# A change to a kernel

A Trainium2 kernel in raw Bass. Each change is traced through the code before it is run; then its result is given, and at the end why.

## The kernel

This version passes the check below.

~~~python
from contextlib import ExitStack
import concourse.bass as bass
from concourse import mybir
F32 = mybir.dt.float32
F32R = mybir.dt.float32r
U8 = mybir.dt.uint8
ALU = mybir.AluOpType
ACT = mybir.ActivationFunctionType
P = 128
LN_EPS = 1e-5
FLT_MAX = 3.4028234663852886e38
def wait(eng, sem, value):
    if isinstance(value, int) and value <= 0:
        return
    eng.wait_ge(sem, value)
def build_block(nc, x, attn_bias, cond, attn_mask, key_padding, w_qkv, b_qkv, w_proj, b_proj,
                w_ss1, b_ss1, w_ss2, b_ss2, w_mlp1, b_mlp1, w_mlp2, b_mlp2, out):
    B, S, H = x.shape
    NH = 16
    D = H // NH
    DFF = w_mlp1.shape[1]
    TT = S // P
    CT = H // P
    FT = DFF // P
    PAIRS = NH // 2
    GROUPS = NH // 4
    UNITS = PAIRS * 2
    ROWS = 96
    Q_LO, Q_HI, K_HI, K_LO = range(4)
    HALF = NH // 2
    SCALE = float(D) ** -0.5
    assert (S, H, D, TT, CT, FT) == (256, 256, 16, 2, 2, 8)
    parts = nc.dram_tensor("qk_parts", (B, 2, 4, HALF, D, S), F32, kind="Internal").ap()
    with ExitStack() as ctx:
        def sb(name, shape, dt=F32):
            return ctx.enter_context(nc.sbuf_tensor(name, shape, dt))
        def bank(name):
            return ctx.enter_context(nc.psum_tensor(name, [P, 2, S], F32))
        def sem(name):
            return ctx.enter_context(nc.semaphore(name))
        tokens = sb("tokens", [P, B, TT, H])
        wqkv_hi = sb("wqkv_hi", [P, CT, 3 * H], F32R)
        wqkv_lo = sb("wqkv_lo", [P, CT, 3 * H], F32R)
        wproj_hi = sb("wproj_hi", [P, CT, H], F32R)
        wproj_lo = sb("wproj_lo", [P, CT, H], F32R)
        w1_hi = sb("w1_hi", [P, CT, DFF], F32R)
        w1_lo = sb("w1_lo", [P, CT, DFF], F32R)
        w2_hi = sb("w2_hi", [P, FT, H], F32R)
        w2_lo = sb("w2_lo", [P, FT, H], F32R)
        ident = sb("ident", [P, P])
        mod = sb("mod", [P, 8, B])
        bias_cols = sb("bias_cols", [P, 20])
        b_qk_col, b_ss_col, b_1_col = bias_cols[:, 0:4], bias_cols[:, 4:12], bias_cols[:, 12:20]
        b_v_row = sb("b_v_row", [P, H])
        b_proj_row = sb("b_proj_row", [P, H])
        b_2_row = sb("b_2_row", [P, H])
        pad_keys = sb("pad_keys", [P, B, S], U8)
        base_bias = sb("base_bias", [P, TT, S])
        bias = sb("bias", [P, TT, S])
        ln_st = sb("ln_st", [P, TT, 6])
        ln_mv = sb("ln_mv", [P, TT, 2])
        ln_ve = sb("ln_ve", [P, TT])
        ln_rs = sb("ln_rs", [P, TT])
        minus_half = sb("minus_half", [P, TT])
        xhat = sb("xhat", [P, TT, H])
        hT = sb("hT", [P, CT, S])
        hT_hi = sb("hT_hi", [P, CT, S], F32R)
        hT_lo = sb("hT_lo", [P, CT, S], F32R)
        qk = sb("qk", [P, 4, CT, S], F32R)
        stack_mem = sb("stack", [P, 2, 2, HALF, S], F32R)
        stack = stack_mem[0:ROWS]
        v_next = sb("v_next", [P, TT, H])
        v_ones = sb("v_ones", [P, TT, NH, 32])
        shifted = sb("shifted", [P, 8, 2, S])
        row_max = sb("row_max", [P, UNITS, 2])
        probs_t = sb("probs_t", [P, 8, 2, S])
        attn_t = sb("attn_t", [P, GROUPS, S])
        inv_sum = sb("inv_sum", [P, TT, NH])
        attn = sb("attn", [P, TT, NH, D])
        attnT_hi = sb("attnT_hi", [P, CT, S], F32R)
        attnT_lo = sb("attnT_lo", [P, CT, S], F32R)
        gelu = shifted[:, 0:4].rearrange("p a b c -> p (a b) c")
        gelu_hi = sb("gelu_hi", [P, FT, S], F32R)
        gelu_lo = sb("gelu_lo", [P, FT, S], F32R)
        last_gelu_hi, last_gelu_lo = stack_mem[:, 0, 0], stack_mem[:, 0, 1]
        result = sb("result", [P, TT, H])
        bias_rows = attn_t[0:20, 3, 0:P]
        cnd = attn_t[0:B, 0]
        sigmoid_den = sb("sigmoid_den", [P, CT, B])
        sigmoid = sb("sigmoid", [P, CT, B])
        siluT = sb("siluT", [P, CT, B])
        w1_raw = probs_t[:, 0:4].rearrange("p a b c -> p (a b c)").rearrange("p (t n) -> p t n", t=CT)
        w2_raw = result[:]
        wss_raw = shifted[:, 0:4].rearrange("p a b c -> p (a b c)").rearrange("p (l t n) -> p l t n", l=2, t=CT)
        wqkv_raw = shifted[:, 4:7].rearrange("p a b c -> p (a b c)").rearrange("p (t n) -> p t n", t=CT)
        wproj_raw = shifted[:, 7].rearrange("p b c -> p (b c)").rearrange("p (t n) -> p t n", t=CT)
        scores_ps = [bank("scores_ps0"), bank("scores_ps1")]
        trans_ps = [bank("trans_ps0"), bank("trans_ps1")]
        attn_ps = [bank("attn_ps0"), bank("attn_ps1")]
        job_x = bank("job_x")
        job_y = bank("job_y")
        ld_cond, ld_wss1, ld_wss2, ld_qkv, ld_proj, ld_w1, ld_w2 = (sem(n) for n in (
            "ld_cond", "ld_wss1", "ld_wss2", "ld_qkv", "ld_proj", "ld_w1", "ld_w2"))
        ld_rows, ld_cols, ld_bias, x_loaded = (sem(n) for n in (
            "ld_rows", "ld_cols", "ld_bias", "x_loaded"))
        cols_transposed, cols_ready = sem("cols_transposed"), sem("cols_ready")
        stack_zeroed, half_ready = sem("stack_zeroed"), sem("half_ready")
        ident_zero, ident_ready, consts_ready = sem("ident_zero"), sem("ident_ready"), sem("consts_ready")
        cond_exp, cond_chain = sem("cond_exp"), sem("cond_chain")
        cond_transposed, siluT_ready, mod_products, mod_sum, mod_ready = (sem(n) for n in (
            "cond_transposed", "siluT_ready", "mod_products", "mod_sum", "mod_ready"))
        wq_scaled, wqkv_rounded, wqkv_split = sem("wq_scaled"), sem("wqkv_rounded"), sem("wqkv_split")
        w_rounded, w_split = sem("w_rounded"), sem("w_split")
        base_ready, bias_ready, bq_scaled = sem("base_ready"), sem("bias_ready"), sem("bq_scaled")
        ln_stats, ln_moments, ln_var_eps, ln_rstd, xhat_ready = (sem(n) for n in (
            "ln_stats", "ln_moments", "ln_var_eps", "ln_rstd", "xhat_ready"))
        x_transposed, h_modulated, h_rounded, h_split = (sem(n) for n in (
            "x_transposed", "h_modulated", "h_rounded", "h_split"))
        first_products, q_products, k_products, v_products = sem("first_products"), sem("q_products"), sem("k_products"), sem("v_products")
        q_rounded, k_rounded, q_split, k_split = (sem(n) for n in (
            "q_rounded", "k_rounded", "q_split", "k_split"))
        v_evacuated, v_installed = sem("v_evacuated"), sem("v_installed")
        stack_loaded = [sem(f"stack_loaded{j}") for j in range(2)]
        parts_saved = [sem(f"parts_saved{j}") for j in range(2)]
        scores_ready, maxed, shift_done, transposed, exp_done, attended = (sem(n) for n in (
            "scores_ready", "maxed", "shift_done", "transposed", "exp_done", "attended"))
        attn_evacuated, o_transposed, sums_inverted, normalized = (sem(n) for n in (
            "attn_evacuated", "o_transposed", "sums_inverted", "normalized"))
        n_transposed, n_rounded, n_split = sem("n_transposed"), sem("n_rounded"), sem("n_split")
        proj_products, x_biased, x1_ready, x1_biased = (sem(n) for n in (
            "proj_products", "x_biased", "x1_ready", "x1_biased"))
        up_products, gelu_ready, gelu_rounded, gelu_split = (sem(n) for n in (
            "up_products", "gelu_ready", "gelu_rounded", "gelu_split"))
        down_products, result_ready, stored = sem("down_products"), sem("result_ready"), sem("stored")
        block = ctx.enter_context(nc.Block())
        @block.sync
        def _(sp):
            x_view = x.rearrange("b (t p) c -> p b t c", p=P)
            out_view = out.rearrange("b (t p) c -> p b t c", p=P)
            def load_x(b):
                wait(sp, x_loaded, 16 * b)
                sp.nop(nofuse=True)
                sp.dma_start(tokens[:, bass.ds(b, 1)], x_view[:, bass.ds(b, 1)]).then_inc(x_loaded, 16)
            load_x(0)
            sp.dma_start(wss_raw[:, 0], w_ss1.rearrange("(t p) n -> p t n", p=P)).then_inc(ld_wss1, 16)
            sp.dma_start(wqkv_raw, w_qkv.rearrange("(t p) n -> p t n", p=P)).then_inc(ld_qkv, 16)
            load_x(1)
            sp.dma_start(w1_raw, w_mlp1.rearrange("(t p) n -> p t n", p=P)).then_inc(ld_w1, 16)
            for t in range(TT):
                sp.dma_start(base_bias[:, t], attn_bias[t * P:(t + 1) * P, :]).then_inc(ld_bias, 16)
                sp.dma_start(bias[:, t], attn_mask[t * P:(t + 1) * P, :]).then_inc(ld_bias, 16)
            sp.dma_start(wproj_raw, w_proj.rearrange("(t p) n -> p t n", p=P)).then_inc(ld_proj, 16)
            load_x(2)
            def load_w2(n):
                if n:
                    sp.wait_ge(w_split, 3 + n)
                sp.dma_start(w2_raw, w_mlp2.rearrange("(t p) n -> p t n", p=P)[:, 2 * n:2 * n + 2]).then_inc(ld_w2, 16)
            load_w2(0)
            def save_parts(b, x0, j):
                sp.dma_start(parts[bass.ds(b, 1), j, x0:x0 + 2].rearrange("o x h d n -> (h d) (o x) n"),
                             qk[:, x0:x0 + 2, j].bitcast(F32)).then_inc(parts_saved[j], 16)
            def load_stack(b, first=False):
                for j in range(2):
                    sp.wait_ge(parts_saved[j], 32 * b + 32)
                    sp.nop(nofuse=True)
                    if not first:
                        sp.wait_ge(scores_ready, UNITS * (b - 1) + HALF * (j + 1))
                    sp.nop(nofuse=True)
                    for r, sides, x0, n in ((0, slice(0, 2), Q_HI, 2), (1, slice(0, 1), Q_HI, 1), (1, slice(1, 2), K_LO, 1),
                                            (2, slice(0, 1), Q_LO, 1), (2, slice(1, 2), K_HI, 1)):
                        src = parts[bass.ds(b, 1), j, x0:x0 + n].rearrange("o x h d n -> d (o x h) n")
                        sp.dma_start(stack[r * D:(r + 1) * D, j, sides].rearrange("d s h n -> d (s h) n").bitcast(F32),
                                     src).then_inc(stack_loaded[j], 16)
            def next_stack(b):
                for x0, split in ((Q_LO, q_split), (K_HI, k_split)):
                    sp.wait_ge(split, 2 * b + 2)
                    sp.nop(nofuse=True)
                    for j in range(2):
                        save_parts(b, x0, j)
                load_stack(b)
            for j in range(2):
                sp.wait_ge(q_split, j + 1)
                save_parts(0, Q_LO, j)
                sp.wait_ge(k_split, j + 1)
                save_parts(0, K_HI, j)
            sp.wait_ge(stack_zeroed, 1)
            load_stack(0, first=True)
            load_x(3)
            next_stack(1)
            load_w2(1)
            with sp.Fori(1, B - 3) as b:
                next_stack(b + 1)
                load_x(b + 3)
            load_w2(2)
            next_stack(B - 2)
            next_stack(B - 1)
            load_w2(3)
            with sp.Fori(0, B) as c:
                sp.wait_ge(result_ready, c + 1)
                sp.nop(nofuse=True)
                sp.dma_start(out_view[:, bass.ds(c, 1)], result[:].rearrange("p (o t) c -> p o t c", o=1)).then_inc(stored, 16)
                sp.wait_ge(stored, 16 * c + 16)
                sp.nop(nofuse=True)
        @block.gpsimd
        def _(pool):
            pool.memset(ident[:], 0.0).then_inc(ident_zero, 1)
            pool.wait_ge(ident_zero, 1)
            pool.affine_select(out=ident[:], in_=ident[:], compare_op=ALU.not_equal, fill=1.0, base=0,
                               pattern=[[-1, P]], channel_multiplier=1).then_inc(ident_ready, 1)
            pool.memset(minus_half[:], -0.5).then_inc(half_ready, 1)
            pool.wait_ge(half_ready, 1)
            def rstd(i):
                pool.wait_ge(ln_var_eps, i + 1)
                wait(pool, xhat_ready, 2 * i)
                pool.tensor_tensor(ln_rs[:], ln_ve[:], minus_half[:], ALU.pow).then_inc(ln_rstd, 1)
            def add_b_proj(b):
                pool.wait_ge(xhat_ready, 2 * b + 2)
                xb = tokens[:, bass.ds(b, 1)].rearrange("p o t c -> p (o t) c")
                pool.tensor_tensor(xb, xb, b_proj_row[:].unsqueeze(1).to_broadcast([P, TT, H]),
                                   ALU.add).then_inc(x_biased, 1)
            def shift_unit(b, u):
                pool.wait_ge(maxed, 2 * (UNITS * b + u) + 2)
                s = shifted[:, u % 8]
                pool.tensor_tensor(s, s, row_max[:, u, :].unsqueeze(2).to_broadcast([P, 2, S]),
                                   ALU.subtract).then_inc(shift_done, 1)
            rstd(0)
            pool.memset(stack.bitcast(F32), 0.0).then_inc(stack_zeroed, 1)
            def split_weights(n, raw, hi, lo):
                pool.wait_ge(w_rounded, n + 1)
                pool.tensor_tensor(lo, raw, hi.bitcast(F32), ALU.subtract).then_inc(w_split, 1)
            split_weights(0, w1_raw[:, 0], w1_hi[:, 0], w1_lo[:, 0])
            rstd(1)
            split_weights(1, w1_raw[:, 1], w1_hi[:, 1], w1_lo[:, 1])
            split_weights(2, wproj_raw, wproj_hi[:], wproj_lo[:])
            pool.wait_ge(ld_cols, 16 * 4)
            add_b_proj(0)
            add_b_proj(1)
            def add_b_2(c):
                pool.wait_ge(xhat_ready, 2 * (B + c) + 2)
                xb = tokens[:, bass.ds(c, 1)].rearrange("p o t c -> p (o t) c")
                pool.tensor_tensor(xb, xb, b_2_row[:].unsqueeze(1).to_broadcast([P, TT, H]),
                                   ALU.add).then_inc(x1_biased, 1)
            def batch(b, chunk=None, w2_part=None):
                for u in range(UNITS):
                    shift_unit(b, u)
                    if u == 13 and w2_part is not None:
                        f = slice(2 * w2_part, 2 * w2_part + 2)
                        split_weights(3 + w2_part, w2_raw, w2_hi[:, f], w2_lo[:, f])
                    if u == 3:
                        rstd(b + 2)
                    if u == 9:
                        add_b_proj(b + 2) if chunk is None else add_b_2(chunk)
            batch(0, w2_part=0)
            batch(1, w2_part=1)
            with pool.Fori(2, B - 2) as b:
                batch(b)
            batch(B - 2, chunk=0, w2_part=2)
            batch(B - 1, chunk=1, w2_part=3)
            with pool.Fori(2, B) as c:
                rstd(B + c)
                add_b_2(c)
        @block.scalar
        def _(act):
            act.dma_start(cnd, cond).then_inc(ld_cond, 16)
            for r0, n, src in ((0, 4, b_qkv[0:2 * H]), (4, 4, b_ss1), (8, 4, b_ss2), (12, FT, b_mlp1)):
                act.dma_start(bias_rows[r0:r0 + n], src.rearrange("(t p) -> t p", p=P)).then_inc(ld_rows, 16)
            act.wait_ge(cond_transposed, 1)
            act.activation(sigmoid_den[:], job_x[:, :, 0:B], ACT.Exp, scale=-1.0).then_inc(cond_exp, 1)
            act.dma_start(wss_raw[:, 1], w_ss2.rearrange("(t p) n -> p t n", p=P)).then_inc(ld_wss2, 16)
            for row, src in ((b_v_row, b_qkv[2 * H:3 * H]), (b_proj_row, b_proj), (b_2_row, b_mlp2)):
                act.dma_start(row[:], src.rearrange("(o n) -> o n", o=1).to_broadcast([P, H])).then_inc(ld_cols, 16)
            act.dma_start(pad_keys[:], key_padding.rearrange("(o b) n -> o b n", o=1).to_broadcast([P, B, S])).then_inc(ld_cols, 16)
            def modulate(i, b, layer):
                act.wait_ge(x_transposed, i + 1)
                wait(act, h_split, i)
                for t in range(CT):
                    act.activation(hT[:, t], job_y[:, t], ACT.Identity,
                                   scale=mod[:, 4 * layer + t, bass.ds(b, 1)],
                                   bias=mod[:, 4 * layer + CT + t, bass.ds(b, 1)]).then_inc(h_modulated, 1)
            def round_q(b):
                act.wait_ge(q_products, b + 1)
                for t in range(CT):
                    wait(act, parts_saved[t], 32 * b)
                    act.activation(qk[:, Q_HI, t], job_x[:, t], ACT.Identity,
                                   bias=b_qk_col[:, t:t + 1]).then_inc(q_rounded, 1)
            def round_k(b):
                act.wait_ge(k_products, b + 1)
                for t in range(CT):
                    wait(act, parts_saved[t], 32 * b)
                    act.activation(qk[:, K_HI, t], job_y[:, t], ACT.Identity,
                                   bias=b_qk_col[:, CT + t:CT + t + 1]).then_inc(k_rounded, 1)
            def exp_unit(b, p, kt):
                n = UNITS * b + 2 * p + kt
                act.wait_ge(transposed, n + 1)
                if kt == 0:
                    wait(act, attended, GROUPS * b + p // 2 - 1)
                act.activation(probs_t[:, 2 * (p % 4) + kt], trans_ps[kt][:], ACT.Exp).then_inc(exp_done, 1)
            def evacuate_attn(b, j):
                act.wait_ge(attended, GROUPS * b + 2 * j + 2)
                wait(act, o_transposed, 2 * b)
                act.activation(attn_t[:, 2 * j:2 * j + 2], attn_ps[j][:], ACT.Copy).then_inc(attn_evacuated, 1)
            def round_attn(b):
                act.wait_ge(n_transposed, b + 1)
                wait(act, proj_products, b)
                act.activation(attnT_hi[:], job_x[:], ACT.Copy).then_inc(n_rounded, 1)
            act.wait_ge(mod_ready, 1)
            act.wait_ge(bq_scaled, 1)
            def round_weights(raw, hi):
                act.activation(hi, raw, ACT.Copy).then_inc(w_rounded, 1)
            modulate(0, 0, 0)
            act.wait_ge(ld_w1, 16)
            for t in range(CT):
                round_weights(w1_raw[:, t], w1_hi[:, t])
            for t in range(CT):
                act.wait_ge(*((q_products, 1) if t == CT - 1 else (first_products, 1)))
                act.activation(qk[:, Q_HI, t], scores_ps[t][:, 0], ACT.Identity,
                               bias=b_qk_col[:, t:t + 1]).then_inc(q_rounded, 1)
                act.wait_ge(*((k_products, 1) if t == CT - 1 else (first_products, 2)))
                act.activation(qk[:, K_HI, t], trans_ps[t][:, 0], ACT.Identity,
                               bias=b_qk_col[:, CT + t:CT + t + 1]).then_inc(k_rounded, 1)
            modulate(1, 1, 0)
            act.wait_ge(ld_proj, 16)
            round_weights(wproj_raw, wproj_hi[:])
            round_q(1)
            round_k(1)
            act.wait_ge(w_split, 2)
            def gelu_part(c, j):
                act.wait_ge(up_products, 4 * c + j + 1)
                wait(act, gelu_split, 4 * (c - 1) + j + 1)
                ps = (scores_ps + trans_ps)[j]
                for k in range(2):
                    act.activation(gelu[:, 2 * j + k], ps[:, k], ACT.Gelu,
                                   bias=b_1_col[:, 2 * j + k:2 * j + k + 1]).then_inc(gelu_ready, 1)
            def batch(b, prev=True, cur=True, nxt=True, nxt2=True, chunk=None, qk=True, w2_part=None):
                for s in range(PAIRS):
                    for kt in range(2):
                        if s >= 3 and cur:
                            exp_unit(b, s - 3, kt)
                        if s < 3 and prev:
                            exp_unit(b - 1, s + 5, kt)
                    if s == 0 and nxt and qk:
                        round_q(b + 1)
                    if s == 1 and nxt and qk:
                        round_k(b + 1)
                    if s == 3 and prev:
                        evacuate_attn(b - 1, 1)
                    if s == 3 and not cur:
                        gelu_part(0, 0)
                        gelu_part(0, 1)
                        gelu_part(0, 2)
                    if s == 3 and nxt2:
                        modulate(b + 2, b + 2, 0)
                    if s == 3 and chunk is not None:
                        modulate(B + chunk, chunk, 1)
                    if s == 5 and prev:
                        round_attn(b - 1)
                    if s == 7 and cur:
                        evacuate_attn(b, 0)
                    if s == 6 and w2_part is not None:
                        act.wait_ge(ld_w2, 16 * (w2_part + 1))
                        round_weights(w2_raw, w2_hi[:, 2 * w2_part:2 * w2_part + 2])
            batch(0, prev=False, qk=False, w2_part=0)
            batch(1, w2_part=1)
            with act.Fori(2, B - 2) as b:
                batch(b)
            batch(B - 2, nxt2=False, chunk=0, w2_part=2)
            batch(B - 1, nxt=False, nxt2=False, chunk=1, w2_part=3)
            batch(B, cur=False, nxt=False, nxt2=False)
            gelu_part(0, 3)
            modulate(B + 2, 2, 1)
            for j in range(4):
                gelu_part(1, j)
            modulate(B + 3, 3, 1)
            with act.Fori(2, B - 2) as c:
                for j in range(4):
                    gelu_part(c, j)
                modulate(B + c + 2, c + 2, 1)
            for c in range(B - 2, B):
                for j in range(4):
                    gelu_part(c, j)
        @block.vector
        def _(dve):
            dve.memset(v_ones[:], 1.0).then_inc(consts_ready, 1)
            def tokens_of(b):
                return tokens[:, bass.ds(b, 1)].rearrange("p o t c -> p (o t) c")
            def ln_moments_of(i, b):
                for t in range(TT):
                    dve.bn_stats(ln_st[:, t], tokens_of(b)[:, t]).then_inc(ln_stats, 1)
                dve.wait_ge(ln_stats, 2 * i + 2)
                dve.nop(nofuse=True)
                for t in range(TT):
                    dve.bn_aggr(ln_mv[:, t], ln_st[:, t]).then_inc(ln_moments, 1)
                dve.wait_ge(ln_moments, 2 * i + 2)
                dve.tensor_scalar(ln_ve[:], ln_mv[:, :, 1], LN_EPS, None, ALU.add).then_inc(ln_var_eps, 1)
            def ln_normalize(i, b):
                dve.wait_ge(ln_rstd, i + 1)
                wait(dve, x_transposed, i)
                for t in range(TT):
                    dve.tensor_scalar(xhat[:, t], tokens_of(b)[:, t], ln_mv[:, t, 0:1], ln_rs[:, t:t + 1],
                                      ALU.subtract, ALU.mult).then_inc(xhat_ready, 1)
            def split_h(i):
                dve.wait_ge(h_modulated, 2 * i + 2)
                dve.tensor_copy(hT_hi[:], hT[:]).then_inc(h_rounded, 1)
                dve.wait_ge(h_rounded, i + 1)
                dve.tensor_tensor(hT_lo[:], hT[:], hT_hi[:].bitcast(F32), ALU.subtract).then_inc(h_split, 1)
            dve.wait_ge(x_loaded, 16)
            ln_moments_of(0, 0)
            ln_normalize(0, 0)
            dve.wait_ge(cond_exp, 1)
            dve.tensor_scalar(sigmoid_den[:], sigmoid_den[:], 1.0, None, ALU.add).then_inc(cond_chain, 1)
            dve.wait_ge(cond_chain, 1)
            dve.reciprocal(sigmoid[:], sigmoid_den[:]).then_inc(cond_chain, 1)
            dve.wait_ge(cond_chain, 2)
            dve.tensor_tensor(siluT[:], job_x[:, :, 0:B], sigmoid[:], ALU.mult).then_inc(siluT_ready, 1)
            dve.wait_ge(cols_transposed, 1)
            dve.tensor_copy(bias_cols[:], attn_ps[1][:, 0, 0:20]).then_inc(cols_ready, 1)
            dve.wait_ge(cols_ready, 1)
            dve.tensor_scalar(bias_cols[:, 0:2], bias_cols[:, 0:2], SCALE, None, ALU.mult).then_inc(bq_scaled, 1)
            dve.wait_ge(ld_qkv, 16)
            dve.tensor_scalar(wqkv_raw[:, :, 0:H], wqkv_raw[:, :, 0:H], SCALE, None, ALU.mult).then_inc(wq_scaled, 1)
            dve.wait_ge(wq_scaled, 1)
            dve.tensor_copy(wqkv_hi[:], wqkv_raw).then_inc(wqkv_rounded, 1)
            dve.wait_ge(wqkv_rounded, 1)
            dve.tensor_tensor(wqkv_lo[:], wqkv_raw, wqkv_hi[:].bitcast(F32), ALU.subtract).then_inc(wqkv_split, 1)
            def add_mod_bias(layer):
                dve.wait_ge(mod_products, layer + 1)
                m = slice(4 * layer, 4 * layer + 4)
                dve.tensor_tensor(mod[:, m], attn_ps[0][:, layer, 0:4 * B].rearrange("p (m b) -> p m b", b=B),
                                  b_ss_col[:, m].unsqueeze(2).to_broadcast([P, 4, B]), ALU.add).then_inc(mod_sum, 1)
                dve.wait_ge(mod_sum, layer + 1)
                scales = mod[:, 4 * layer:4 * layer + CT]
                dve.tensor_scalar(scales, scales, 1.0, None, ALU.add).then_inc(mod_ready, 1)
            add_mod_bias(0)
            split_h(0)
            dve.wait_ge(x_loaded, 32)
            ln_moments_of(1, 1)
            def make_bias(b):
                wait(dve, maxed, 2 * UNITS * b)
                pad = pad_keys[:, bass.ds(b, 1)].to_broadcast([P, TT, S])
                dve.scalar_tensor_tensor(bias[:], pad, -FLT_MAX, base_bias[:], ALU.mult, ALU.add).then_inc(bias_ready, 1)
            def split_qk(b, hi, lo, ps, cols, rounded, split):
                dve.wait_ge(rounded, 2 * b + 2)
                for t in range(CT):
                    dve.scalar_tensor_tensor(qk[:, lo, t], ps[:, t], cols[:, t:t + 1],
                                             qk[:, hi, t].bitcast(F32), ALU.add, ALU.subtract).then_inc(split, 1)
            def split_q(b):
                split_qk(b, Q_HI, Q_LO, job_x, b_qk_col[:, 0:CT], q_rounded, q_split)
            def split_k(b):
                split_qk(b, K_HI, K_LO, job_y, b_qk_col[:, CT:2 * CT], k_rounded, k_split)
            def evacuate_v(b):
                dve.wait_ge(v_products, b + 1)
                wait(dve, v_installed, b)
                dve.tensor_tensor(v_next[:], job_x[:], b_v_row[:].unsqueeze(1).to_broadcast([P, TT, H]),
                                  ALU.add).then_inc(v_evacuated, 1)
            def install_v(b):
                dve.wait_ge(v_evacuated, b + 1)
                wait(dve, attended, GROUPS * b)
                dve.tensor_copy(v_ones[:, :, :, 0:D], v_next[:].rearrange("p t (h d) -> p t h d", d=D)).then_inc(v_installed, 1)
            def bias_and_max(b, u):
                n = UNITS * b + u
                p, qt = u // 2, u % 2
                dve.wait_ge(scores_ready, n + 1)
                if qt == 0:
                    wait(dve, transposed, n - 6)
                dve.nop(nofuse=True)
                for k in range(2):
                    dve.tensor_tensor_reduce(out=shifted[:, u % 8, k], in0=scores_ps[qt][:, k], in1=bias[:, qt],
                                             scale=1.0, scalar=-FLT_MAX, op0=ALU.add, op1=ALU.max,
                                             accum_out=row_max[:, u, k:k + 1]).then_inc(maxed, 1)
            def normalize(b, qt):
                ps = (job_x, job_y)[qt][:].rearrange("p a b -> p (a b)").rearrange("p (h e) -> p h e", e=32)
                dve.wait_ge(o_transposed, 2 * b + qt + 1)
                dve.reciprocal(inv_sum[:, qt], ps[:, :, D]).then_inc(sums_inverted, 1)
                dve.wait_ge(sums_inverted, 2 * b + qt + 1)
                wait(dve, n_transposed, b)
                dve.tensor_tensor(attn[:, qt], ps[:, :, 0:D], inv_sum[:, qt].unsqueeze(2).to_broadcast([P, NH, D]),
                                  ALU.mult).then_inc(normalized, 1)
            def split_attn(b):
                dve.wait_ge(n_rounded, b + 1)
                dve.tensor_tensor(attnT_lo[:], job_x[:], attnT_hi[:].bitcast(F32), ALU.subtract).then_inc(n_split, 1)
            def first_residual(b):
                dve.wait_ge(proj_products, b + 1)
                dve.wait_ge(x_biased, b + 1)
                xb = tokens[:, bass.ds(b, 1)].rearrange("p o t c -> p (o t) c")
                dve.tensor_tensor(xb, job_y[:], xb, ALU.add).then_inc(x1_ready, 1)
            def split_first(t, hi, lo, ps, col, rounded, split):
                dve.wait_ge(rounded, t + 1)
                dve.scalar_tensor_tensor(qk[:, lo, t], ps, col, qk[:, hi, t].bitcast(F32),
                                         ALU.add, ALU.subtract).then_inc(split, 1)
            def split_first_q(t):
                split_first(t, Q_HI, Q_LO, scores_ps[t][:, 0], b_qk_col[:, t:t + 1], q_rounded, q_split)
            def split_first_k(t):
                split_first(t, K_HI, K_LO, trans_ps[t][:, 0], b_qk_col[:, CT + t:CT + t + 1], k_rounded, k_split)
            split_first_q(0)
            dve.wait_ge(ld_bias, 16 * 4)
            dve.tensor_tensor(base_bias[:], bias[:], base_bias[:], ALU.add).then_inc(base_ready, 1)
            split_first_k(0)
            ln_normalize(1, 1)
            split_first_q(1)
            dve.wait_ge(ld_cols, 16 * 4)
            dve.wait_ge(base_ready, 1)
            make_bias(0)
            split_first_k(1)
            evacuate_v(0)
            dve.wait_ge(v_products, 1)
            split_h(1)
            add_mod_bias(1)
            split_q(1)
            dve.wait_ge(w_split, 3)
            dve.wait_ge(bias_ready, 1)
            def split_h2(c):
                wait(dve, up_products, 4 * c)
                split_h(B + c)
            def split_gelu(c, j, g_hi, g_lo):
                dve.wait_ge(gelu_ready, 8 * c + 2 * j + 2)
                if j == 0 and g_hi is gelu_hi:
                    wait(dve, down_products, c)
                part = slice(2 * j, 2 * j + 2)
                dve.tensor_copy(g_hi[:, part], gelu[:, part]).then_inc(gelu_rounded, 1)
                dve.wait_ge(gelu_rounded, 4 * c + j + 1)
                dve.tensor_tensor(g_lo[:, part], gelu[:, part], g_hi[:, part].bitcast(F32),
                                  ALU.subtract).then_inc(gelu_split, 1)
            def batch(b, prev=True, cur=True, nxt=True, nxt2=True, chunk=None, qk=True):
                for s in range(PAIRS):
                    if cur:
                        bias_and_max(b, 2 * s)
                        bias_and_max(b, 2 * s + 1)
                    if s == 0 and not qk:
                        split_k(b + 1)
                    if s == 0 and nxt2:
                        dve.wait_ge(x_loaded, 16 * (b + 3))
                        ln_moments_of(b + 2, b + 2)
                    if s == 0 and chunk is not None:
                        dve.wait_ge(x1_ready, chunk + 1)
                        ln_moments_of(B + chunk, chunk)
                    if s == 1 and nxt and qk:
                        split_q(b + 1)
                    if s == 2 and nxt and qk:
                        split_k(b + 1)
                    if s == 2 and nxt2:
                        ln_normalize(b + 2, b + 2)
                    if s == 2 and chunk is not None:
                        ln_normalize(B + chunk, chunk)
                    if s == 3 and cur:
                        install_v(b)
                    if s == 3 and nxt:
                        evacuate_v(b + 1)
                    if s == 4 and prev:
                        normalize(b - 1, 0)
                        normalize(b - 1, 1)
                    if s == 5 and nxt2:
                        dve.wait_ge(v_products, b + 2)
                        split_h(b + 2)
                    if s == 5 and chunk == 0:
                        dve.wait_ge(v_products, B)
                        split_h(B)
                    if s == 2 and not cur:
                        ln_moments_of(B + 2, 2)
                        ln_normalize(B + 2, 2)
                    if s == 5 and not cur:
                        split_h2(1)
                    if s == 6 and prev:
                        split_attn(b - 1)
                    if s == 6 and not cur:
                        for j in range(4):
                            split_gelu(0, j, gelu_hi, gelu_lo)
                    if s == 7 and nxt:
                        make_bias(b + 1)
                    if s == 7 and prev:
                        first_residual(b - 1)
                    if s == 7 and nxt:
                        dve.wait_ge(bias_ready, b + 2)
            batch(0, prev=False, qk=False)
            batch(1)
            with dve.Fori(2, B - 2) as b:
                batch(b)
            batch(B - 2, nxt2=False, chunk=0)
            batch(B - 1, nxt=False, nxt2=False, chunk=1)
            batch(B, cur=False, nxt=False, nxt2=False)
            def second_residual(c):
                dve.wait_ge(down_products, c + 1)
                dve.wait_ge(x1_biased, c + 1)
                wait(dve, stored, 16 * c)
                xb = tokens[:, bass.ds(c, 1)].rearrange("p o t c -> p (o t) c")
                dve.tensor_tensor(result[:], attn_ps[0][:], xb, ALU.add).then_inc(result_ready, 1)
            def mlp_chunk(c, nxt=True, nxt2=True):
                if nxt2:
                    ln_moments_of(B + c + 2, c + 2)
                if nxt:
                    split_h2(c + 1)
                if nxt2:
                    ln_normalize(B + c + 2, c + 2)
                if nxt:
                    second_residual(c - 1)
                for j in range(4):
                    split_gelu(c, j, gelu_hi if nxt else last_gelu_hi, gelu_lo if nxt else last_gelu_lo)
                if not nxt:
                    second_residual(c - 1)
            mlp_chunk(1)
            with dve.Fori(2, B - 2) as c:
                mlp_chunk(c)
            mlp_chunk(B - 2, nxt2=False)
            mlp_chunk(B - 1, nxt=False, nxt2=False)
            second_residual(B - 1)
        @block.tensor
        def _(pe):
            def products(out, terms):
                last = None
                for n, (l_hi, l_lo, r_hi, r_lo) in enumerate(terms):
                    pe.matmul(out, l_hi, r_hi, start=(n == 0), stop=False)
                    pe.matmul(out, l_hi, r_lo, start=False, stop=False)
                    last = pe.matmul(out, l_lo, r_hi, start=False, stop=(n == len(terms) - 1))
                return last
            def transpose_x(i):
                pe.wait_ge(xhat_ready, 2 * i + 2)
                for t in range(TT):
                    for c in range(CT):
                        last = pe.transpose(job_y[:, c, t * P:(t + 1) * P], xhat[:, t, c * P:(c + 1) * P], ident[:])
                last.then_inc(x_transposed, 1)
            def qk_tiles(b, side, ps, done):
                for t in range(2):
                    cols = slice((2 * side + t) * P, (2 * side + t + 1) * P)
                    last = products(ps[:, t], [(wqkv_hi[:, c, cols], wqkv_lo[:, c, cols], hT_hi[:, c], hT_lo[:, c])
                                               for c in range(CT)])
                last.then_inc(done, 1)
            def q_tiles(b):
                pe.wait_ge(h_split, b + 1)
                wait(pe, v_evacuated, b)
                qk_tiles(b, 0, job_x, q_products)
            def k_tiles(b):
                pe.wait_ge(h_modulated, 2 * b + 2)
                qk_tiles(b, 1, job_y, k_products)
            def v_tiles(b):
                pe.wait_ge(q_split, 2 * b + 2)
                for t in range(TT):
                    rows = slice(t * P, (t + 1) * P)
                    last = products(job_x[:, t], [(hT_hi[:, c, rows], hT_lo[:, c, rows], wqkv_hi[:, c, 2 * H:3 * H],
                                                   wqkv_lo[:, c, 2 * H:3 * H]) for c in range(CT)])
                last.then_inc(v_products, 1)
            def scores(b, p, qt):
                n = UNITS * b + 2 * p + qt
                if qt == 0 and p % 4 == 0:
                    pe.wait_ge(stack_loaded[p // 4], 16 * 5 * (b + 1))
                wait(pe, maxed, 2 * (n - 1))
                for k in range(2):
                    h = 2 * p + k
                    last = pe.matmul(scores_ps[qt][:, k], stack[:, h // HALF, 0, h % HALF, qt * P:(qt + 1) * P],
                                     stack[:, h // HALF, 1, h % HALF],
                                     start=True, stop=True)
                last.then_inc(scores_ready, 1)
            def transpose_scores(b, p, kt):
                n = UNITS * b + 2 * p + kt
                if kt == 0:
                    pe.wait_ge(shift_done, n + 2)
                wait(pe, exp_done, n - 1)
                for k in range(2):
                    for qt in range(TT):
                        last = pe.transpose(trans_ps[kt][:, k, qt * P:(qt + 1) * P],
                                            shifted[:, 2 * (p % 4) + qt, k, kt * P:(kt + 1) * P], ident[:])
                last.then_inc(transposed, 1)
            def attend(b, g):
                pe.wait_ge(exp_done, UNITS * b + 4 * g + 4)
                if g == 0:
                    pe.wait_ge(v_installed, b + 1)
                if g % 2 == 0:
                    wait(pe, attn_evacuated, 2 * b - 1 + g // 2)
                for kt in range(2):
                    for k in range(4):
                        h = 4 * g + k
                        last = pe.matmul(attn_ps[g // 2][32 * k:32 * k + 32, g % 2], v_ones[:, kt, h, :],
                                         probs_t[:, 2 * ((h // 2) % 4) + kt, h % 2], start=(kt == 0), stop=(kt == 1),
                                         tile_position=(0, 32 * k))
                last.then_inc(attended, 1)
            def transpose_o(b, qt):
                if qt == 0:
                    pe.wait_ge(attn_evacuated, 2 * b + 2)
                    wait(pe, n_split, b)
                    wait(pe, x1_ready, b)
                for g in range(GROUPS):
                    last = pe.transpose((job_x, job_y)[qt][:, g // 2, (g % 2) * P:(g % 2 + 1) * P],
                                        attn_t[:, g, qt * P:(qt + 1) * P], ident[:])
                last.then_inc(o_transposed, 1)
            def transpose_attn(b):
                pe.wait_ge(normalized, 2 * b + 2)
                for t in range(TT):
                    for c in range(CT):
                        src = attn[:, t].rearrange("p h d -> p (h d)")[:, c * P:(c + 1) * P]
                        last = pe.transpose(job_x[:, c, t * P:(t + 1) * P], src, ident[:])
                last.then_inc(n_transposed, 1)
            def project(b):
                pe.wait_ge(n_split, b + 1)
                for t in range(TT):
                    rows = slice(t * P, (t + 1) * P)
                    last = products(job_y[:, t], [(attnT_hi[:, c, rows], attnT_lo[:, c, rows], wproj_hi[:, c],
                                                   wproj_lo[:, c]) for c in range(CT)])
                last.then_inc(proj_products, 1)
            pe.wait_ge(ident_ready, 1)
            pe.wait_ge(ld_cond, 16)
            for c in range(CT):
                last = pe.transpose(job_x[:, c, 0:B], cnd[:, c * P:(c + 1) * P], ident[0:B, 0:B])
            last.then_inc(cond_transposed, 1)
            transpose_x(0)
            pe.wait_ge(siluT_ready, 1)
            pe.wait_ge(ld_rows, 16 * 4)
            pe.transpose(attn_ps[1][:, 0, 0:20], bias_rows, ident[0:20, 0:20]).then_inc(cols_transposed, 1)
            def modulation(layer, loaded):
                pe.wait_ge(loaded, 16)
                for m in range(4):
                    for c in range(CT):
                        last = pe.matmul(attn_ps[0][:, layer, m * B:(m + 1) * B], wss_raw[:, layer, c, m * P:(m + 1) * P],
                                         siluT[:, c], start=(c == 0), stop=(c == CT - 1))
                last.then_inc(mod_products, 1)
            modulation(0, ld_wss1)
            pe.wait_ge(wqkv_split, 1)
            pe.wait_ge(h_split, 1)
            for t in range(CT):
                for side, ps, done in ((0, scores_ps, q_products), (1, trans_ps, k_products)):
                    cols = slice((2 * side + t) * P, (2 * side + t + 1) * P)
                    products(ps[t][:, 0], [(wqkv_hi[:, c, cols], wqkv_lo[:, c, cols], hT_hi[:, c], hT_lo[:, c])
                                           for c in range(CT)]).then_inc(
                        done if t == CT - 1 else first_products, 1)
            transpose_x(1)
            v_tiles(0)
            modulation(1, ld_wss2)
            q_tiles(1)
            k_tiles(1)
            pe.wait_ge(k_split, 2)
            pe.wait_ge(mod_sum, 2)
            pe.wait_ge(consts_ready, 1)
            pe.wait_ge(w_split, 3)
            up_ps = scores_ps + trans_ps
            def mlp_up_part(c, j):
                if j == 0:
                    pe.wait_ge(h_split, B + c + 1)
                wait(pe, gelu_ready, 8 * (c - 1) + 2 * j + 2)
                for k in range(2):
                    cols = slice((2 * j + k) * P, (2 * j + k + 1) * P)
                    last = products(up_ps[j][:, k], [(w1_hi[:, t, cols], w1_lo[:, t, cols], hT_hi[:, t], hT_lo[:, t])
                                                     for t in range(CT)])
                last.then_inc(up_products, 1)
            def batch(b, prev=True, cur=True, nxt=True, nxt2=True, chunk=None, qk=True):
                for s in range(PAIRS):
                    for half in range(2):
                        if cur:
                            scores(b, s, half)
                        if s >= 3 and cur:
                            transpose_scores(b, s - 3, half)
                        if s < 3 and prev:
                            transpose_scores(b - 1, s + 5, half)
                    if s == 1 and prev:
                        attend(b - 1, 2)
                    if s == 3 and prev:
                        attend(b - 1, 3)
                    if s == 5 and cur:
                        attend(b, 0)
                    if s == 7 and cur:
                        attend(b, 1)
                    if s == 0 and nxt and qk:
                        q_tiles(b + 1)
                    if s == 1 and nxt and qk:
                        k_tiles(b + 1)
                    if s == (2 if qk else 0) and nxt:
                        v_tiles(b + 1)
                    if s == 3 and nxt2:
                        pe.wait_ge(k_split, 2 * b + 4)
                        transpose_x(b + 2)
                    if s == 3 and chunk is not None:
                        if nxt:
                            pe.wait_ge(k_split, 2 * b + 4)
                        transpose_x(B + chunk)
                    if s == 4 and prev:
                        if nxt:
                            pe.wait_ge(v_evacuated, b + 2)
                        if nxt2 or chunk is not None:
                            pe.wait_ge(h_modulated, 2 * b + 6)
                        transpose_o(b - 1, 0)
                        transpose_o(b - 1, 1)
                    if s == 5 and prev:
                        transpose_attn(b - 1)
                    if s == 7 and prev:
                        project(b - 1)
                    if not cur:
                        if s == 0:
                            pe.wait_ge(maxed, 2 * UNITS * B)
                            mlp_up_part(0, 0)
                        if s == 1:
                            mlp_up_part(0, 1)
                        if s == 3:
                            pe.wait_ge(exp_done, UNITS * B)
                            mlp_up_part(0, 2)
                        if s == 4:
                            mlp_up_part(0, 3)
                        if s == 6:
                            mlp_up_part(1, 0)
            batch(0, prev=False, qk=False)
            batch(1)
            with pe.Fori(2, B - 2) as b:
                batch(b)
            batch(B - 2, nxt2=False, chunk=0)
            batch(B - 1, nxt=False, nxt2=False, chunk=1)
            batch(B, cur=False, nxt=False, nxt2=False)
            def mlp_up(c):
                for j in range(4):
                    mlp_up_part(c, j)
            def mlp_down(c, g_hi, g_lo):
                wait(pe, result_ready, c)
                for t in range(TT):
                    rows = slice(t * P, (t + 1) * P)
                    if t == 0:
                        pe.wait_ge(gelu_split, 4 * c + 4)
                    last = products(attn_ps[0][:, t], [(g_hi[:, f, rows], g_lo[:, f, rows], w2_hi[:, f], w2_lo[:, f])
                                                       for f in range(FT)])
                last.then_inc(down_products, 1)
            def transpose_x2(c):
                wait(pe, h_modulated, 2 * (B + c))
                transpose_x(B + c)
            for j in range(1, 4):
                mlp_up_part(1, j)
            pe.wait_ge(x1_ready, B)
            transpose_x2(2)
            pe.wait_ge(w_split, 7)
            mlp_down(0, gelu_hi, gelu_lo)
            with pe.Fori(2, B - 1) as c:
                mlp_up(c)
                transpose_x2(c + 1)
                mlp_down(c - 1, gelu_hi, gelu_lo)
            mlp_up(B - 1)
            mlp_down(B - 2, gelu_hi, gelu_lo)
            mlp_down(B - 1, last_gelu_hi, last_gelu_lo)
_INS = ['x', 'fside_SxS_0', 'cond_1024', 'mask_SxS_ff0', 'mask_BxS_bf0', 'L0_cond_Wqkv', 'L0_cond_bqkv',
        'L0_cond_Wproj', 'L0_cond_bproj', 'L0_cond_Wss1', 'L0_cond_bss1', 'L0_cond_Wss2', 'L0_cond_bss2',
        'L0_cond_Wmlp1', 'L0_cond_bmlp1', 'L0_cond_Wmlp2', 'L0_cond_bmlp2']
def kernel(**inputs):
    import numpy as _np
    import concourse.bacc as _bacc
    from concourse import mybir as _mybir
    from concourse.bass_utils import run_bass_kernel_spmd as _run
    nc = _bacc.Bacc("TRN2", target_bir_lowering=False, num_devices=1)
    arrays, args = {}, []
    for name in _INS:
        a = _np.ascontiguousarray(inputs[name])
        arrays[f"in_{name}_dram"] = a
        args.append(nc.dram_tensor(f"in_{name}_dram", a.shape, _mybir.dt.from_np(a.dtype), kind="ExternalInput").ap())
    shape = _np.asarray(inputs['x']).shape
    args.append(nc.dram_tensor("out_0_dram", shape, _mybir.dt.float32, kind="ExternalOutput").ap())
    build_block(nc, *args)
    r = _run(nc, [arrays], core_ids=[0])
    return r.results[0]["out_0_dram"]
~~~

## The check

Each version is built for the chip and then run in the instruction-level simulator with its race detector on. The run must end, and the outputs must be finite and agree with the reference within bounds. A version can fail by a data race, a semaphore race, a deadlock, NaN or inf, wrong values, a read of memory that it has not written, or a refusal by the build. The simulator fills memory that was never written with NaN and refuses most reads of bytes that still belong to an earlier tile. The race detector takes semaphore waits and drains, with what follows from them, as order. Queue order serves between TensorE's matmuls and transposes, except in the row-tile case below; on another engine it does not order a compute instruction's write after an earlier compute instruction's read, whatever the distance. It also counts as data races, when nothing orders them, two engines on one PSUM bank and 32-partition quadrant, reads included; two matmuls from different row tiles of one tiling mode into one bank and quadrant; and two Pool instructions in which different Q7 cores both read or both write the same 16 partitions, the cores being counted from each operand's start partition. A wait on an engine's compute instruction covers its earlier compute instructions. Most reads of SBUF or PSUM bytes last written under another tensor's name are refused, padding included.

## Change 1, to the kernel above

~~~diff
--- before.py
+++ after.py
@@ -195,12 +195,16 @@
             next_stack(B - 2)
             next_stack(B - 1)
             load_w2(3)
-            with sp.Fori(0, B) as c:
+            with sp.Fori(0, B - 1) as c:
                 sp.wait_ge(result_ready, c + 1)
                 sp.nop(nofuse=True)
                 sp.dma_start(out_view[:, bass.ds(c, 1)], result[:].rearrange("p (o t) c -> p o t c", o=1)).then_inc(stored, 16)
                 sp.wait_ge(stored, 16 * c + 16)
                 sp.nop(nofuse=True)
+            for t in range(TT):
+                sp.wait_ge(result_ready, B + t)
+                sp.dma_start(out_view[:, B - 1, t], result[:, t]).then_inc(stored, 16)
+            sp.wait_ge(stored, 16 * (B - 1 + TT))
         @block.gpsimd
         def _(pool):
             pool.memset(ident[:], 0.0).then_inc(ident_zero, 1)
@@ -601,7 +605,11 @@
                 mlp_chunk(c)
             mlp_chunk(B - 2, nxt2=False)
             mlp_chunk(B - 1, nxt=False, nxt2=False)
-            second_residual(B - 1)
+            dve.wait_ge(x1_biased, B)
+            dve.wait_ge(stored, 16 * (B - 1))
+            for t in range(TT):
+                dve.wait_ge(down_products, B + t)
+                dve.tensor_tensor(result[:, t], attn_ps[1][:, t], tokens[:, B - 1, t], ALU.add).then_inc(result_ready, 1)
         @block.tensor
         def _(pe):
             def products(out, terms):
@@ -802,14 +810,15 @@
             def mlp_up(c):
                 for j in range(4):
                     mlp_up_part(c, j)
-            def mlp_down(c, g_hi, g_lo):
+            def mlp_down_tile(t, ps, g_hi, g_lo):
+                rows = slice(t * P, (t + 1) * P)
+                return products(ps[:, t], [(g_hi[:, f, rows], g_lo[:, f, rows], w2_hi[:, f], w2_lo[:, f])
+                                           for f in range(FT)])
+            def mlp_down(c):
                 wait(pe, result_ready, c)
+                pe.wait_ge(gelu_split, 4 * c + 4)
                 for t in range(TT):
-                    rows = slice(t * P, (t + 1) * P)
-                    if t == 0:
-                        pe.wait_ge(gelu_split, 4 * c + 4)
-                    last = products(attn_ps[0][:, t], [(g_hi[:, f, rows], g_lo[:, f, rows], w2_hi[:, f], w2_lo[:, f])
-                                                       for f in range(FT)])
+                    last = mlp_down_tile(t, attn_ps[0], gelu_hi, gelu_lo)
                 last.then_inc(down_products, 1)
             def transpose_x2(c):
                 wait(pe, h_modulated, 2 * (B + c))
@@ -819,14 +828,16 @@
             pe.wait_ge(x1_ready, B)
             transpose_x2(2)
             pe.wait_ge(w_split, 7)
-            mlp_down(0, gelu_hi, gelu_lo)
+            mlp_down(0)
             with pe.Fori(2, B - 1) as c:
                 mlp_up(c)
                 transpose_x2(c + 1)
-                mlp_down(c - 1, gelu_hi, gelu_lo)
+                mlp_down(c - 1)
             mlp_up(B - 1)
-            mlp_down(B - 2, gelu_hi, gelu_lo)
-            mlp_down(B - 1, last_gelu_hi, last_gelu_lo)
+            mlp_down(B - 2)
+            pe.wait_ge(gelu_split, 4 * B)
+            for t in range(TT):
+                mlp_down_tile(t, attn_ps[1], last_gelu_hi, last_gelu_lo).then_inc(down_products, 1)
 _INS = ['x', 'fside_SxS_0', 'cond_1024', 'mask_SxS_ff0', 'mask_BxS_bf0', 'L0_cond_Wqkv', 'L0_cond_bqkv',
         'L0_cond_Wproj', 'L0_cond_bproj', 'L0_cond_Wss1', 'L0_cond_bss1', 'L0_cond_Wss2', 'L0_cond_bss2',
         'L0_cond_Wmlp1', 'L0_cond_bmlp1', 'L0_cond_Wmlp2', 'L0_cond_bmlp2']
~~~

### Trace

1. The diff, hunk by hunk.
   - Sync queue: the output loop becomes `sp.Fori(0, B - 1)`. After it come two half stores of `result[:, t]` to `out_view[:, B - 1, t]`, each after `sp.wait_ge(result_ready, B + t)`, and a final wait on `stored`.
   - Vector queue: `second_residual(B - 1)` is replaced by waits on `x1_biased` and `stored`, then a loop over t that waits `down_products >= B + t` and adds `attn_ps[1][:, t]` to `tokens[:, B - 1, t]` into `result[:, t]`, incrementing `result_ready`.
   - Tensor queue, definitions: `mlp_down_tile(t, ps, g_hi, g_lo)` is split out. `mlp_down(c)` always uses `attn_ps[0]`, `gelu_hi` and `gelu_lo`.
   - Tensor queue, calls: the last chunk runs two tiles into `attn_ps[1]`, each with its own `down_products` increment.

2. Counts on `down_products`. B is not printed, so take B = 16 as an example. `mlp_down(0)` gives 1. The loop `pe.Fori(2, B - 1)` calls `mlp_down(c - 1)` for c = 2..14, that is chunks 1..13, giving 14. `mlp_down(B - 2)` gives 15. The last two tiles give 16 and 17. The vector queue waits `B + t`, which is 16 for t = 0 and 17 for t = 1. `second_residual(14)` waits 15. Every wait can be met, and tile 0's increment is the one that meets 16, since the matmuls complete in issue order.

3. Counts on `result_ready`. `second_residual(c - 1)` is called from `mlp_chunk(1)` up to `mlp_chunk(B - 1)`, covering chunks 0..14, so 15 increments. The new loop adds 16 and 17. The sync loop waits c + 1 for c = 0..14, up to 15, and the tail waits 16 and 17. On the tensor queue `mlp_down(14)` waits `result_ready >= 14`, met by `second_residual(13)`. The last chunk has no such wait. Does it need one? Its output goes to `attn_ps[1]`, while the pending reader `second_residual(14)` reads `attn_ps[0]`, a different bank. That suspicion closes on the bank name.

4. Counts on `stored`. The loop stores reach 16 * 15 = 240, and each trip waits for its own store. `dve.wait_ge(stored, 16 * (B - 1))` is 240, so `result` is free before it is overwritten. Could a half store's partial increments meet that wait? The half stores are issued after `result_ready` 16, which is incremented after the wait has passed, so no. The two half stores can be in flight together on one semaphore, but the only wait after them is `16 * (B - 1 + TT)` = 272, the full total. No intermediate value is relied on.

5. Is there a cycle? The vector queue's new waits need `x1_biased` B, from `add_b_2` of the last Pool trip, and `stored` 240, which needs `result_ready` 15 from earlier in the same vector program. The tensor tail needs `gelu_split` 4 * B = 64. `split_gelu(15, j, ...)` supplies the last four in `mlp_chunk(B - 1)`, before `second_residual(14)`. With `g_hi` equal to `last_gelu_hi`, those splits skip the `down_products` wait. Nothing waits backward, so no deadlock.

6. Old contents of `attn_ps[1]`. Earlier users are the `bias_cols` copy and the attention groups 2 and 3, evacuated by `evacuate_attn(b, 1)`. In the last `batch(B, ...)`, `transpose_o` has `pe.wait_ge(attn_evacuated, 2 * b + 2)`, with b = B - 1 giving 2 * B, which covers the final ScalarE read. The tensor queue passes that before the MLP tail, so the first new matmul is ordered after it. The mod sums live in `attn_ps[0]`. Closed by that wait.

7. Operand legality and sources. `attn_ps[1][:, t]` is [128, 256] fp32, `tokens[:, B - 1, t]` and `result[:, t]` are [128, 256]. VectorE has one PSUM input and one SBUF input, all starting at partition 0. The stores split `result` by t, [128, 256] each, matching `out_view[:, B - 1, t]`. `last_gelu_hi` and `last_gelu_lo` are parts of `stack_mem` written by `split_gelu` before use, exactly under that tensor. Their use after the stack's readers is unchanged: the tensor queue's scores are done long before `gelu_ready` of the last chunk.

8. Does the new split let the two engines meet in one bank? `bank(name)` allocates `[P, 2, S]` fp32: 2 * 256 * 4 = 2048 bytes per partition, exactly one bank. So `attn_ps[1][:, 0]` and `attn_ps[1][:, 1]` are two halves of the same bank, on all four quadrants. The tail is:
   `for t in range(TT): mlp_down_tile(t, attn_ps[1], last_gelu_hi, last_gelu_lo).then_inc(down_products, 1)`.
   Tile 0 has 8 terms of 3 matmuls, 24 in all, and its last one raises `down_products` to 16. The tensor queue then goes straight on to tile 1, 24 more matmuls writing `attn_ps[1][:, 1]`, with no wait between.

9. The vector side at that moment: `dve.wait_ge(down_products, B + t)` with t = 0 passes at 16, and `dve.tensor_tensor(result[:, t], attn_ps[1][:, t], ...)` reads the first half of the bank. Is there a line that orders this read against tile 1's writes? The read precedes the vector queue's wait for 17, and nothing on the tensor queue waits for `result_ready` B. Is it possible that another condition delays the vector read until tile 1 is finished? The waits on `x1_biased` and `stored` may delay it on some schedule, but neither depends on tile 1, so they create no order. The pair is unordered in both directions.

10. What the rules say of it. The Trainium skill's PSUM page states that a TensorE write and a VectorE read on one bank and quadrant at the same time raise a collision, disjoint columns included, and that semaphores must guard by bank and quadrant rather than by address. The check counts two engines on one bank and quadrant as a data race, so disjoint columns do not help. The original form avoided this because a single `down_products` increment followed both tiles.

11. Does tile 1's `start=True` hurt tile 0? It clears the bank's written bits, but not its data, and tile 0 is finished, so its sums remain. No wrong value comes from that. The remaining half, t = 1, waits for 17, after all writes, and is clean. The other chunks in `mlp_down(c)` keep their single increment after both tiles and the `result_ready` wait, so the loop form stays ordered. Its moved `gelu_split` wait now merely precedes both tiles, as it effectively did.

12. Weighing. Semaphore counts, the deadlock check, the operands and the reuse of the older bank contents all close. One fault remains: the VectorE read of `attn_ps[1][:, 0]` and TensorE's writes of `attn_ps[1][:, 1]` share one 2 KiB bank with nothing ordering them. It is a missing edge in the program, so it is there on every schedule. The forecast is a data race reported as a PSUM bank conflict in the last chunk.

Verdict before the run: it fails with a data race (chance of passing: 4 in 100).

### Result

The version failed with a data race.

~~~text
PsumBankConflict: PSUM bank conflict (core 0): DVE READ(attn_ps1) and the earlier PE WRITE(attn_ps1) both use PSUM bank 5, partitions 0-31, and nothing orders them: the earlier instruction is PE instruction #4691 and engine DVE is only synchronized with PE instructions through #4667.
Prior Instruction I-4094 :  PE Matmult out=[dt.float32@attn_ps1_set+256:[[512, 128], [1, 256]]] in=[dt.float32r@w2_hi_set+1792:[[2048, 128], [1, 256]], dt.float32r@stack_set+3968:[[8192, 128], [1, 128]]] start_tensor_calc=False stop_tensor_calc=True tile_size=(128, 128) tile_position=(0, 0)  update:S[down_products]++1
Current Instruction I-2228 : DVE TensorTensor wait:S[down_products]>=16 out=[dt.float32@result_set:[[512, 128], [1, 256]]] in=[dt.float32@attn_ps1_set:[[512, 128], [1, 256]], dt.float32@tokens_set+7680:[[8192, 128], [1, 256]]] op=AluOpType.add  update:S[result_ready]++1
~~~

## Trying a fix

Steps 8 and 9 found this. The message's wait for 16 is tile 0's read; PE #4691, 24 past #4667, is tile 1's last matmul at `attn_ps1_set+256`. Tile 1 needs its own bank: `job_x` is free and keeps the halves overlapped, unlike a wait.

~~~diff
--- before.py
+++ after.py
@@ -610,5 +610,5 @@
             for t in range(TT):
                 dve.wait_ge(down_products, B + t)
-                dve.tensor_tensor(result[:, t], attn_ps[1][:, t], tokens[:, B - 1, t], ALU.add).then_inc(result_ready, 1)
+                dve.tensor_tensor(result[:, t], (attn_ps[1], job_x)[t][:, t], tokens[:, B - 1, t], ALU.add).then_inc(result_ready, 1)
         @block.tensor
         def _(pe):
@@ -838,5 +838,5 @@
             pe.wait_ge(gelu_split, 4 * B)
             for t in range(TT):
-                mlp_down_tile(t, attn_ps[1], last_gelu_hi, last_gelu_lo).then_inc(down_products, 1)
+                mlp_down_tile(t, (attn_ps[1], job_x)[t], last_gelu_hi, last_gelu_lo).then_inc(down_products, 1)
 _INS = ['x', 'fside_SxS_0', 'cond_1024', 'mask_SxS_ff0', 'mask_BxS_bf0', 'L0_cond_Wqkv', 'L0_cond_bqkv',
         'L0_cond_Wproj', 'L0_cond_bproj', 'L0_cond_Wss1', 'L0_cond_bss1', 'L0_cond_Wss2', 'L0_cond_bss2',
~~~

Tile 0's read and tile 1's writes now use different banks, and tile 1's read waits for 17. The new risk is an old reader of `job_x`: the last is `split_attn(B - 1)`, after `round_attn(B - 1)`, and `project(B - 1)` waits for its `n_split` long before the tail. No count or space total changes. A second fault in the half stores is possible, but their waits and bytes close, so a pass is likely. Chance of passing: 94 in 100.

The patched version passed the check.

The pass confirms in the simulator that `job_x` is free at the tail and that the new counts hold; the patched version was not run on a chip. The patch cures the fault: the first read and tile 1's writes now use two banks. It adds no wait and gives up no part of the change, so that read may still overlap tile 1.

## Why change 1 failed

The deciding rule is that two engines may not use one PSUM bank and 32-partition quadrant with nothing ordering them, even at disjoint columns. It stands in the check and on the Trainium skill's PSUM page. Before the change, one `down_products` increment followed both tiles, and `wait(pe, result_ready, c)` kept the next chunk out of the bank until its read was done. On a chip, an actual overlap can raise `PSUM_COLLISION`, and a colliding reader mostly gets wrong data.

The trace in hindsight. The forecast was right, and steps 8 and 9 decided it: the bank size, and the lack of any tensor-queue wait for the read of half 0. The assumed B = 16 in step 2 is confirmed by the printed wait and the `tokens` offset. The first failure did not by itself settle the counts of steps 2 to 5. The patched version leaves those counts alone and passes, which supports them in the simulator.

To carry over. When one completion increment is split so that a reader can start on half of a PSUM tile, compute whether both halves lie in one 2 KiB bank and share a 32-partition quadrant. If they do, the other half's TensorE writes must be ordered with the read or moved to another bank or to other quadrants.
